# A change to a kernel

A Trainium2 kernel in raw Bass. Each change is traced through the code before it is run; then its result is given, and at the end why.

## The inputs

The reference program's inputs, by name, type and shape:

~~~text
L0_attn_x: float32 [16, 512, 128]
L0_attn_Wq: float32 [16, 64, 128]
L0_attn_bq: float32 [16, 64]
L0_attn_Wk: float32 [16, 64, 128]
L0_attn_bk: float32 [16, 64]
L0_attn_Wv: float32 [16, 64, 128]
L0_attn_bv: float32 [16, 64]
L0_attn_proj: float32 [1024, 128]
L0_ffn_W: float32 [128, 128]
L0_ffn_Wp: float32 [32, 128]
L0_ffn_bp: float32 [32]
L0_ffn_sim: float32 [32, 4]
L0_ffn_temp: float32 [1]
L0_ffn_Wd0: float32 [1, 128]
L0_ffn_Wu0: float32 [128, 1]
L0_ffn_Wd1: float32 [2, 128]
L0_ffn_Wu1: float32 [128, 2]
L0_ffn_Wd2: float32 [4, 128]
L0_ffn_Wu2: float32 [128, 4]
L0_ffn_Wd3: float32 [8, 128]
L0_ffn_Wu3: float32 [128, 8]
~~~

## The kernel

This version passes the check below. Parts that the changes do not touch are left out, as marked.

~~~python
from contextlib import ExitStack
import concourse.bass as bass
from concourse import mybir
F32 = mybir.dt.float32
F32R = mybir.dt.float32r
ALU = mybir.AluOpType
ACT = mybir.ActivationFunctionType
AX_X = mybir.AxisListType.X
P = 128
NBATCH, S, E = 16, 512, 128
H, DH = 16, 64
NPAIR = H // 2
# ... lines 13 to 26 stand in the diff
UNITS = NPAIR * NBLK
OCT = 8
NOCT = H // OCT
OCT_PAIRS = OCT // 2
# ... lines 31 to 38 stand in the diff
LEAD = {"k": NBLK, "q": NBLK + 1}
# ... lines 40 to 61 stand in the diff
def count_jobs(s, kinds=None):
    jobs = [j for j in JOBS if bank_of(j) == bank_of(s) and (kinds is None or JOBS[j][0] in kinds)]
    return len([j for j in jobs if j in AHEAD]) + len([j for j in jobs if j <= s]), len(jobs)
class Counts:
    def __init__(self, eng, b):
        self.eng, self.b, self.base = eng, b, {}
    def at(self, per_batch, k):
        if isinstance(self.b, int):
            return self.b * per_batch + k
        if per_batch not in self.base:
            self.base[per_batch] = self.eng.snap(self.b * per_batch)
        return self.base[per_batch] + k if k else self.base[per_batch]
    def fixed(self, value):
        if not isinstance(value, int):
            self.eng.compute_val(value)
        return value
    def head(self, s, h):
# ... lines 79 to 84 stand in the diff
        per_pair = 16 * (COPIES["q"] + COPIES["k"])
        return self.at(per_pair * NPAIR // 2, per_pair * (p // 2 + 1))
    def oct(self, o):
        return self.at(NOCT, o + 1)
    def job(self, s, back=0):
        n, per_batch = count_jobs(s)
        return self.at(per_batch, n - back * per_batch)
    def hi(self, s, back=0):
        n, per_batch = count_jobs(s, HI_KINDS)
        return self.at(per_batch, n - back * per_batch)
def due(s, lag, every, first, tail):
    n, rest = divmod(s - lag, every)
    return None if rest or (first and n < 0) or (tail and n >= 0) else n
def wait(eng, semaphore, value):
    if not isinstance(value, int) or value > 0:
        eng.wait_ge(semaphore, value)
def own(h):
    return slice(DH * h, DH * h + DH)
def other(h):
    return own(1 - h)
def width(s):
    return P * (s % NBLK + 1)
def build(nc, x, Wq, bq, Wk, bk, Wv, bv, proj, W, Wp, bp, sim, temp, Wd, Wu, out):
    with ExitStack() as ctx:
        def sb(name, shape, dt=F32):
            return ctx.enter_context(nc.sbuf_tensor(name, shape, dt))
        def psum(name):
            return ctx.enter_context(nc.psum_tensor(name, [P, S], F32))
        def sem(name):
            return ctx.enter_context(nc.semaphore(name))
        scores = [psum(f"scores{h}") for h in range(2)]
        ptp = [psum(f"ptp{h}") for h in range(2)]
        zp = psum("zp")
# ... lines 118 to 124 left out
        small_in = sb("small_in", [P, 3, P])
# ... lines 126 to 128 left out
        wrd = sb("wrd", [P, NRD])
        up_parts = sb("up_parts", [P, PARTS, PART], F32R)
# ... lines 131 to 144 left out
        power = sb("power", [P, 2, NBLK])
# ... lines 146 to 152 left out
        xt = sb("xt", [P, S])
# ... lines 154 to 161 left out
        k_low = sb("k_low", [P, 2, 2, S], F32R)
# ... lines 163 to 165 left out
        k_lo = sb("k_lo", [P, S], F32R)
        v_sb = sb("v_sb", [P, NBLK, H * DH])
        nmax = sb("nmax", [P, NROT, 2])
        den = sb("den", [P, NROT, 2])
        rden = sb("rden", [P, NROT, 2])
        prob = sb("prob", [P, NROT, 2, S])
        pt = sb("pt", [P, 2, 2, NBLK, S])
        w_in = [pt[:, n // 2, n % 2, 0:2, :].rearrange("p a (c e) -> p (a c) e", e=E) for n in range(3)]
        projs = pt[:, 1, 1, 0:2, :].rearrange("p a (c e) -> p (a c) e", e=E)
        bv_b = pt[:, 1, 1, 2:4, :].rearrange("p a b -> p (a b)")
        z_hi = sb("z_hi", [P, 2, NPAIR, OCT, ROWS], F32R)
# ... lines 177 to 189 stand in the diff
        bqk_loaded = sem("bqk_loaded")
        proj_loaded = sem("proj_loaded")
        proj_split = sem("proj_split")
        bv_loaded = sem("bv_loaded")
        sim_loaded = sem("sim_loaded")
        small_loaded = sem("small_loaded")
        xin_loaded = sem("xin_loaded")
        xres_loaded = sem("xres_loaded")
# ... lines 198 to 203 stand in the diff
        w_lo_ready = sem("w_lo_ready")
        up_ready = sem("up_ready")
        bqk_bank_ready = sem("bqk_bank_ready")
        bqk_ready = sem("bqk_ready")
# ... lines 208 to 222 left out
        r_ready = sem("r_ready")
        pn_ready = sem("pn_ready")
        t_ready = sem("t_ready")
        pt_ready = [sem(f"pt_ready{h}") for h in range(2)]
        pv_ready = sem("pv_ready")
        z_hi_ready = sem("z_hi_ready")
        z_ready = sem("z_ready")
# ... lines 230 to 232 left out
        final_ready = sem("final_ready")
        job_ready = [sem(f"job_ready{n}") for n in range(2)]
        job_hi = [sem(f"job_hi{n}") for n in range(2)]
        job_done = [sem(f"job_done{n}") for n in range(2)]
# ... lines 237 to 242 stand in the diff
        gated_ready = sem("gated_ready")
        r_chain = sem("r_chain")
        def z_views(p):
            both = zp[:].rearrange("p (r c) -> p c r", c=NPAIR)
# ... lines 247 to 256 left out
        def _(sp):
            def tok(t):
                return t.rearrange("(n p) e -> p n e", p=P)
            sp.dma_start(xin[:], tok(x[0])).then_inc(xin_loaded, 16)
            def load_weights(n, w):
                sp.dma_start(w_in[n], w.rearrange("(c a) d e -> (a d) c e", a=2)).then_inc(w_loaded[n], 16)
            load_weights(0, Wq)
            for n, t in enumerate((bq, bk)):
                sp.dma_start(bqk_in[NPAIR * n:NPAIR * (n + 1), :],
                             t.rearrange("(c a) d -> c (a d)", a=2)).then_inc(bqk_loaded, 16)
            load_weights(1, Wk)
            sp.dma_start(sim_b[:].rearrange("p a b -> p (a b)"),
                         sim.rearrange("a b -> (a b)").partition_broadcast(P)).then_inc(sim_loaded, 16)
# ... lines 270 to 282 stand in the diff
                if isinstance(b, int):
                    return tok(t[b])
                return t[bass.ds(b, 1), :, :].rearrange("o (n p) e -> p (o n) e", p=P)
            def move(c, s):
                kind, n = JOBS[s]
                bank, moved = bank_of(s), qk_moved[n % 2]
                sp.wait_ge(job_hi[bank], c.hi(s))
                for h in range(2):
                    if kind == "q":
                        sp.dma_start(q_parts[own(h), h, n % 2, :].bitcast(F32),
                                     q_hi[own(h), n % 2, :].bitcast(F32)).then_inc(moved, 16)
                    else:
# ... lines 295 to 308 stand in the diff
                if not last:
                    sp.wait_ge(xn_ready, c.at(1, 1))
                    sp.dma_start(xin[:], rows(x, b + 1)).then_inc(xin_loaded, 16)
# ... lines 312 to 314 left out
                if not first:
                    sp.wait_ge(final_ready, c.at(1, 0))
                    sp.dma_start(rows(out, b - 1), osb[:]).then_inc(out_stored, 16)
                for s in MOVED_STEPS:
                    if s >= STEP_FINAL and not (last and s in AHEAD):
                        move(c, s)
                    if s == STEP_XRES:
                        if not first:
# ... lines 323 to 329 stand in the diff
            batch(0)
            with sp.Fori(1, last_batch) as b:
                batch(b)
            batch(last_batch)
            sp.wait_ge(final_ready, NBATCH)
            sp.dma_start(tok(out[last_batch]), osb[:]).then_inc(out_stored, 16)
            sp.wait_ge(out_stored, 16 * NBATCH)
        @block.gpsimd
        def _(pool):
            nc.gpsimd.memset(ident[:], 0.0).then_inc(zeroed, 1)
            nc.gpsimd.memset(mask[:], 0.0).then_inc(zeroed, 1)
            nc.gpsimd.memset(power[:, 0, :], -0.5).then_inc(zeroed, 1)
# ... lines 342 to 349 stand in the diff
                pool.wait_ge(consts_ready, 1 + odd)
                diagonal = mask[64 * odd:64 * odd + 64, S - P:S]
                nc.gpsimd.affine_select(out=diagonal, in_=diagonal, compare_op=ALU.is_ge, fill=MASKED,
                                        base=odd, pattern=[[-1, P]], channel_multiplier=2).then_inc(consts_ready, 1)
            def layernorm(c):
                pool.wait_ge(var_ready, c.at(1, 2))
                nc.gpsimd.tensor_tensor(rstd[:], var_eps[:], power[:, 0, :], ALU.pow).then_inc(rstd_ready, 1)
                nc.gpsimd.tensor_tensor(xn[:], xin[:], meanvar[:, :, 0:1].to_broadcast([P, NBLK, E]), ALU.subtract)\
                    .then_inc(ln_centred, 1)
                pool.wait_ge(ln_centred, c.at(1, 2))
                pool.wait_ge(rstd_ready, c.at(1, 2))
                nc.gpsimd.tensor_tensor(xn[:], xn[:], rstd[:].unsqueeze(2).to_broadcast([P, NBLK, E]), ALU.mult)\
# ... lines 362 to 367 stand in the diff
            nc.gpsimd.tensor_tensor(proj_lo[:], projs, proj_hi[:].bitcast(F32), ALU.subtract).then_inc(proj_split, 1)
            pool.wait_ge(simsq_ready, 1)
# ... lines 370 to 386 stand in the diff
                        pool.wait_ge(job_done[bank_of(STEP_ROUTER)], c.job(STEP_ROUTER))
                        nc.gpsimd.tensor_tensor(usq[:], u[:], u[:], ALU.mult)
                        nc.gpsimd.tensor_tensor(uprod[:], u[:].unsqueeze(2).to_broadcast([P, NBLK, NEXP, PROJ]),
# ... lines 390 to 395 stand in the diff
            with pool.Fori(1, NBATCH - 1) as b:
                batch(b, False)
            batch(NBATCH - 1, True)
        @block.scalar
        def _(act):
            def weights(n):
                for bank in (2 * n, 2 * n + 1):
                    act.wait_ge(wbank_ready, bank + 1)
                    nc.scalar.activation(w_hi[n][:, S * (bank % 2):S * (bank % 2) + S], weight_banks[bank][:], ACT.Copy)\
                        .then_inc(w_hi_ready, 1)
            def job(c, s, back=0):
                kind, n = JOBS[s]
                bank = bank_of(s)
                if kind not in HI_KINDS:
                    return
                act.wait_ge(job_ready[bank], c.job(s, back))
                if kind == "xt":
                    nc.scalar.activation(xt_hi[:], jobp[bank][:], ACT.Copy)
                    nc.scalar.activation(by_parity(xq_hi[:]), evens_first(jobp[bank][:]), ACT.Copy)
                    nc.scalar.activation(xt[:], jobp[bank][:], ACT.Copy).then_inc(job_hi[bank], 1)
                elif kind == "k":
                    nc.scalar.activation(k_hi[:], jobp[bank][:], ACT.Identity,
                                         bias=bqk[:, NPAIR + n:NPAIR + n + 1]).then_inc(job_hi[bank], 1)
                else:
# ... lines 420 to 426 stand in the diff
            def evacuate_sum(c):
                act.wait_ge(o_ready, c.at(NOCT, 0))
                nc.scalar.activation(y_t[:], outp[:], ACT.Copy).then_inc(y_copied, 1)
            def exponentials(c, s):
                for h in range(2):
                    act.wait_ge(sm_ready, c.head(s, h))
                    part = prob[:, s % NROT, h, 0:width(s)]
                    nc.scalar.activation(part, part, ACT.Exp,
                                         bias=nmax[:, s % NROT, h:h + 1], scale=-1.0,
                                         accum_out=den[:, s % NROT, h:h + 1]).then_inc(p_ready, 1)
            def evacuate_pt(c, s):
# ... lines 438 to 444 stand in the diff
            weights(0)
            weights(1)
            act.wait_ge(bqk_ready, 1)
            for s in AHEAD:
                job(Counts(act, -1), s)
# ... lines 450 to 454 left out
            def step(c, s, first=False, last=False, tail=False):
# ... lines 456 to 458 left out
                if not tail:
# ... lines 460 to 463 left out
                    if s == STEP_EXPERTS:
                        act.wait_ge(lg_ready, c.at(1, 1))
                        nc.scalar.activation(lg[:, 3, :, :], lg[:, 2, :, :], ACT.Exp).then_inc(lg_exp, 1)
                unit = due(s, LAG_T, 1, first, tail)
# ... lines 468 to 485 left out
        def _(dve):
            def statistics(c, half):
                dve.wait_ge(xin_loaded, c.at(16, 32))
                for n in range(2 * half, 2 * half + 2):
                    last = nc.vector.bn_stats(stats[:, n, :], xin[:, n, :])
                if half == 1:
                    last.then_inc(ln_chain, 1)
            def aggregates(c):
                dve.wait_ge(ln_chain, c.at(2, 3))
                nc.vector.memset(eps[:], LN_EPS)
                for n in range(NBLK):
                    last = nc.vector.bn_aggr(meanvar[:, n, :], stats[:, n, :])
# ... lines 498 to 501 left out
            def job(c, s, back=0):
                kind, n = JOBS[s]
                bank = bank_of(s)
                src = jobp[bank]
                if kind in HI_KINDS:
                    dve.wait_ge(job_hi[bank], c.hi(s, back))
                else:
                    dve.wait_ge(job_ready[bank], c.job(s, back))
                if kind == "k":
                    done = nc.vector.scalar_tensor_tensor(
                        out=k_lo[:], in0=src[:], scalar=bqk[:, NPAIR + n:NPAIR + n + 1],
                        in1=k_hi[:].bitcast(F32), op0=ALU.add, op1=ALU.subtract)
                elif kind == "q":
                    done = nc.vector.scalar_tensor_tensor(
                        out=q_lo[:, n % 2, :], in0=src[:], scalar=bqk[:, n:n + 1],
                        in1=q_hi[:, n % 2, :].bitcast(F32), op0=ALU.add, op1=ALU.subtract)
                elif kind == "xt":
                    nc.vector.tensor_tensor(xt_lo[:], src[:], xt_hi[:].bitcast(F32), ALU.subtract)
                    done = nc.vector.tensor_tensor(by_parity(xq_lo[:]), evens_first(src[:]),
                                                   by_parity(xq_hi[:].bitcast(F32)), ALU.subtract)
                elif kind == "v":
                    cols = slice(S * (n // NBLK), S * (n // NBLK) + S)
                    done = nc.vector.scalar_tensor_tensor(
# ... lines 525 to 531 stand in the diff
                else:
                    done = nc.vector.tensor_copy(gated_t[:], src[0:PARTS * PART, :])
                done.then_inc(job_done[bank], 1)
            before = Counts(dve, -1)
# ... lines 536 to 540 left out
            def link(ins):
                links[0] += 1
                ins.then_inc(setup_chain, 1)
                dve.wait_ge(setup_chain, links[0])
            def weights(n):
                for bank in (2 * n, 2 * n + 1):
                    dve.wait_ge(w_hi_ready, bank + 1)
                    cols = slice(S * (bank % 2), S * (bank % 2) + S)
                    nc.vector.tensor_tensor(w_lo[n][:, cols], weight_banks[bank][:], w_hi[n][:, cols].bitcast(F32),
                                            ALU.subtract).then_inc(w_lo_ready, 1)
            weights(0)
            dve.wait_ge(bqk_bank_ready, 1)
            nc.vector.tensor_copy(bqk[:], jobp[0][:, 0:2 * NPAIR]).then_inc(bqk_ready, 1)
            weights(1)
            for s in AHEAD:
                job(before, s)
                if JOBS[s][0] == "xt":
                    weights(2)
                    dve.wait_ge(sim_loaded, 32)
                    nc.vector.tensor_scalar(temp_c[:], temp_b[:], CLAMP_MAX, None, ALU.min).then_inc(temp_ready, 1)
                if JOBS[s][0] == "k":
# ... lines 562 to 571 stand in the diff
                .then_inc(simsq_ready, 1)
            def rest():
                dve.wait_ge(proj_split, 2)
                dve.wait_ge(small_bank_ready, 1)
                link(nc.vector.tensor_copy(wt_hi[:], zp[:, 0:P]))
                nc.vector.tensor_tensor(wt_lo[:], zp[:, 0:P], wt_hi[:].bitcast(F32), ALU.subtract).then_inc(small_ready, 1)
                nc.vector.tensor_copy(wrd[:], zp[:, P:P + NRD]).then_inc(small_ready, 1)
                nc.vector.tensor_copy(wut[:], zp[0:PARTS * PART, 2 * P:3 * P]).then_inc(small_ready, 1)
# ... lines 580 to 585 left out
                nc.vector.tensor_scalar(simn[:], sim_unit[:], gate_scale[:, 0:1], None, ALU.mult).then_inc(simn_ready, 1)
            def reciprocals(c, s):
                dve.wait_ge(p_ready, c.head(s, 1))
                nc.vector.reciprocal(rden[:, s % NROT, :], den[:, s % NROT, :]).then_inc(r_ready, 1)
            def maximum(c, s):
                cols = width(s)
                for h in range(2):
                    scored, turned = c.fixed(c.head(s, h)), c.fixed(c.head(s - NROT, h))
                    dve.wait_ge(consts_ready, 3)
                    dve.wait_ge(s_ready, scored)
                    wait(dve, t_ready, turned)
                    nc.vector.tensor_tensor_reduce(
                        out=prob[:, s % NROT, h, 0:cols], in0=scores[h][:, 0:cols], in1=mask[:, S - cols:S],
                        scale=-INV_SCALE, scalar=HUGE, op0=ALU.add, op1=ALU.min,
                        accum_out=nmax[:, s % NROT, h:h + 1]).then_inc(sm_ready, 1)
            def evacuate_pt(c, s):
# ... lines 602 to 608 stand in the diff
                dve.wait_ge(z_hi_ready, c.pair(p))
                high, both, low = z_views(p)
                nc.vector.tensor_tensor(low, both, high.bitcast(F32), ALU.subtract).then_inc(z_ready, 1)
            def final(c):
                dve.wait_ge(y_ready, c.at(1, 0))
                dve.wait_ge(xres_loaded, c.at(16, 0))
                nc.vector.tensor_tensor(osb[:].rearrange("p n e -> p (n e)"), jobp[bank_of(STEP_OUT)][:],
                                        xres[:].rearrange("p n e -> p (n e)"), ALU.add).then_inc(final_ready, 1)
            def router(c, t):
                def prior(n):
                    dve.wait_ge(r_chain, c.at(R_CHAIN, n))
# ... lines 620 to 693 stand in the diff
                    maximum(c, s)
                    router(c, 2 * s)
                unit = due(s, 1, 1, first, tail)
                if unit is not None:
                    reciprocals(c, unit)
                unit = due(s, LAG_T, 1, first, tail)
# ... lines 700 to 733 left out
        def _(pe):
            def job(c, s):
                kind, n = JOBS[s]
                bank = bank_of(s)
                dst = jobp[bank]
                if s == STEP_OUT + 2:
                    wait(pe, final_ready, c.at(1, 0))
                wait(pe, job_done[bank], c.job(s) - 1)
                if kind in ("q", "k"):
                    w = 0 if kind == "q" else 1
                    cols = slice(P * n, P * n + P)
                    high, low = (xq_hi, xq_lo) if kind == "q" else (xt_hi, xt_lo)
                    for a, m in ((w_hi, high), (w_hi, low), (w_lo, high)):
                        done = nc.tensor.matmul(dst[:], a[w][:, cols], m[:], start=a is w_hi and m is high,
                                                stop=a is w_lo)
                elif kind == "v":
                    cols, keys = slice(S * (n // NBLK), S * (n // NBLK) + S), slice(P * (n % NBLK), P * (n % NBLK) + P)
                    for a, m in ((xt_hi, w_hi), (xt_hi, w_lo), (xt_lo, w_hi)):
                        done = nc.tensor.matmul(dst[:], a[:, keys], m[2][:, cols], start=a is xt_hi and m is w_hi,
                                                stop=a is xt_lo)
                elif kind == "xt":
                    pe.wait_ge(xn_ready, c.at(1, 2))
                    for i in range(NBLK):
                        done = nc.tensor.transpose(dst[:, P * i:P * i + P], xn[:, i, :], ident[:])
# ... lines 758 to 764 stand in the diff
                    for i in range(NBLK):
                        done = nc.tensor.transpose(dst[0:PARTS * PART, P * i:P * i + P],
                                                   gated_parts[:, i, :, :].rearrange("p a b -> p (a b)").bitcast(F32),
                                                   ident[:])
                done.then_inc(job_ready[bank], 1)
            def weights(n):
                pe.wait_ge(w_loaded[n], 16)
                for bank in (2 * n, 2 * n + 1):
                    for j in range(4):
                        last = nc.tensor.transpose(weight_banks[bank][:, P * j:P * j + P],
                                                   w_in[n][:, 4 * (bank % 2) + j, :], ident[:])
                    last.then_inc(wbank_ready, 1)
            pe.wait_ge(consts_ready, 1)
# ... lines 778 to 782 left out
            for s in AHEAD:
                kind = JOBS[s][0]
# ... lines 785 to 794 left out
            def rest():
                pe.wait_ge(small_loaded, 16 * n_small)
# ... lines 797 to 799 left out
                nc.tensor.transpose(zp[0:PARTS * PART, 2 * P:3 * P],
                                    up_parts[:].rearrange("p a b -> p (a b)").bitcast(F32), ident[:])\
                    .then_inc(small_bank_ready, 1)
            def score(c, s):
# ... lines 804 to 809 stand in the diff
                    nc.tensor.matmul(scores[h][:, 0:width(s)], q_parts[:, h, p % 2, queries],
                                     k_twice[:, h, p % 2, 0:width(s)], start=True, stop=False)
                    nc.tensor.matmul(scores[h][:, 0:width(s)], q_parts[:, h, p % 2, queries],
                                     k_low[:, h, p % 2, 0:width(s)], start=False, stop=True).then_inc(s_ready, 1)
            def transpose(c, s):
                for h in range(2):
                    pe.wait_ge(pn_ready, c.head(s, h))
                    wait(pe, pt_ready[h], c.unit(s - 1))
                    for j in range(s % NBLK + 1):
# ... lines 819 to 842 stand in the diff
                pe.wait_ge(proj_split, 2)
                cols = OCT * ROWS * (o % NOCT)
                for n in range(NPAIR // 4 * quarter, NPAIR // 4 * (quarter + 1)):
                    for a, m in ((proj_hi, z_hi), (proj_hi, z_lo), (proj_lo, z_hi)):
                        done = nc.tensor.matmul(outp[:, cols:cols + OCT * ROWS], a[:, n, :], m[:, o % 2, n, :, :],
                                                start=False, stop=False, skip_group_check=True)
                if quarter == 3:
                    done.then_inc(o_ready, 1)
            def base(c):
                wait(pe, y_copied, c.at(1, 0))
                for a, m in ((wt_hi, xt_hi), (wt_hi, xt_lo), (wt_lo, xt_hi)):
                    nc.tensor.matmul(outp[:], a[:], m[:], start=a is wt_hi and m is xt_hi, stop=False,
                                     skip_group_check=True)
            def lora(c):
                pe.wait_ge(job_done[bank_of(STEP_GATED)], c.job(STEP_GATED))
                nc.tensor.matmul(outp[:], wut[:], gated_t[:], start=False, stop=False, skip_group_check=True)
            def transpose_sum(c, tail):
                bank = bank_of(STEP_OUT)
                if not tail:
                    pe.wait_ge(job_done[bank], c.job(STEP_OUT))
                pe.wait_ge(y_copied, c.at(1, 0))
                for i in range(NBLK):
                    cols = slice(P * i, P * i + P)
                    done = nc.tensor.transpose(jobp[bank][:, cols], y_t[:, cols], ident[:])
                done.then_inc(y_ready, 1)
            def step(c, s, first=False, last=False, tail=False):
                if not tail:
                    score(c, s)
# ... lines 871 to 879 stand in the diff
                        if n is not None:
                            project(c, NOCT * n + o, quarter)
                if s == STEP_OUT and not first:
                    transpose_sum(c, tail)
                if tail:
# ... lines 885 to 923 left out
~~~

## The check

Each version is built for the chip and then run in the instruction-level simulator with its race detector on. The run must end, and the outputs must be finite and agree with the reference within bounds. A version can fail by a data race, a semaphore race, a deadlock, NaN or inf, wrong values, a read of memory that it has not written, or a refusal by the build. The simulator fills memory that was never written with NaN and refuses most reads of bytes that still belong to an earlier tile.

## Change 1, to the kernel above

~~~diff
--- before.py
+++ after.py
@@ -13,14 +13,14 @@
 NBLK = S // P
 RANKS = (1, 2, 4, 8)
 NEXP = len(RANKS)
-RSUM = sum(RANKS)
+RMAX = max(RANKS)
 PROJ = 32
-NRD = PROJ + RSUM
-RPAD = 48
-PARTS, PART = 3, 32
+PARTS, PART = 3, NEXP * RMAX
+NRD = PROJ + PART
 LN_EPS = 1e-5
 CLAMP_MAX = 4.605170185988092
 L2_EPS = 1e-12
+L2_EPS_SQ = 1e-24
 INV_SCALE = 1.0 / DH ** 0.5
 MASKED = -1e30
 HUGE = 3e38
@@ -31,8 +31,8 @@
 OCT_STEPS = OCT_PAIRS * NBLK
 ROWS = S // H
 LAG_T = 3
-LAG_PV = 8
-LAG_Z = 9
+LAG_PV = (8, 9)
+LAG_Z = 10
 LAG_OUT = ((27, 31, 35, 39), (25, 27, 31, 35))
 NROT = 4
 JOBS = {}
@@ -40,22 +40,23 @@
 for _p in range(NPAIR):
     for _kind in LEAD:
         JOBS[(NBLK * _p - LEAD[_kind]) % UNITS] = (_kind, _p)
-JOBS[6] = ("router", 0)
+JOBS[5] = ("router", 0)
 JOBS[25] = ("xt", 0)
 JOBS[26] = ("gated", 0)
-V_STEPS = (29, 30, 1, 5, 9, 13, 17, 21)
+V_STEPS = (29, 30, 2, 6, 10, 14, 18, 21)
 for _n, _s in enumerate(V_STEPS):
     JOBS[_s] = ("v", _n)
 AHEAD = (25, 27, 28, 29, 30, 31)
 MOVED_STEPS = sorted(_s for _s in JOBS if JOBS[_s][0] in LEAD)
-COPIES = {"q": 4, "k": 6}
+KEY_AHEAD = max(_s for _s in JOBS if JOBS[_s][0] == "k")
+COPIES = {"q": 4, "k": 4}
 HI_KINDS = ("q", "k", "xt")
-STEP_ROUTER, STEP_GATED = 6, 26
+STEP_ROUTER, STEP_GATED = 5, 26
 STEP_EVAC, STEP_BASE, STEP_OUT, STEP_FINAL, STEP_LORA = 20, 23, 22, 23, 29
 STEPS_STATS, STEP_AGGR, STEP_VAR = (15, 19), 20, 21
 STEP_XRES = 28
 STEP_PRODUCTS, STEP_UNORM, STEP_EXPERTS = 8, 12, 17
-R_CHAIN = 20
+R_CHAIN = 14
 R_FIRST = 23
 def bank_of(s):
     return s % 2
@@ -79,6 +80,8 @@
         return self.at(2 * UNITS, 2 * s + h + 1)
     def unit(self, s):
         return self.at(UNITS, s + 1)
+    def values(self, p, h):
+        return self.at(H, 2 * p + h + 1)
     def pair(self, p):
         return self.at(NPAIR, p + 1)
     def moved(self, p):
@@ -177,13 +180,14 @@
         z_lo = sb("z_lo", [P, 2, NPAIR, OCT, ROWS], F32R)
         y_t = sb("y_t", [P, S])
         u = sb("u", [P, NBLK, PROJ])
-        dn = sb("dn", [P, NBLK, RSUM])
+        dn = sb("dn", [P, NBLK, PART])
         usq = sb("usq", [P, NBLK, PROJ])
-        unorm = sb("unorm", [P, 4, NBLK])
+        unorm = sb("unorm", [P, 3, NBLK])
         uprod = sb("uprod", [P, NBLK, NEXP, PROJ])
-        lg = sb("lg", [P, 7, NBLK, NEXP])
+        lg = sb("lg", [P, 9, NBLK, NEXP])
         row = sb("row", [P, 5, NBLK])
-        gated = sb("gated", [P, NBLK, RSUM])
+        ramp = sb("ramp", [P, NBLK, NEXP])
+        gated = sb("gated", [P, NBLK, PART])
         gated_parts = sb("gated_parts", [P, NBLK, PARTS, PART], F32R)
         gated_t = sb("gated_t", [PARTS * PART, S], F32R)
         w_loaded = [sem(f"w_loaded{n}") for n in range(3)]
@@ -198,6 +202,7 @@
         out_stored = sem("out_stored")
         zeroed = sem("zeroed")
         qk_moved = [sem(f"qk_moved{n}") for n in range(2)]
+        low_padded = sem("low_padded")
         consts_ready = sem("consts_ready")
         wbank_ready = sem("wbank_ready")
         w_hi_ready = sem("w_hi_ready")
@@ -237,6 +242,7 @@
         ln_centred = sem("ln_centred")
         products_ready = sem("products_ready")
         unorm_ready = sem("unorm_ready")
+        unorm_clamped = sem("unorm_clamped")
         unorm_root = sem("unorm_root")
         lg_ready = sem("lg_ready")
         lg_exp = sem("lg_exp")
@@ -270,13 +276,12 @@
             sp.dma_start(temp_b[:], temp.partition_broadcast(P)).then_inc(sim_loaded, 16)
             load_weights(2, Wv)
             sp.dma_start(bv_b, bv.rearrange("h d -> (h d)").partition_broadcast(P)).then_inc(bv_loaded, 16)
+            sp.wait_ge(zeroed, 8)
             sp.dma_start(small_in[:, 0, :], W).then_inc(small_loaded, 16)
             sp.dma_start(small_in[0:PROJ, 1, :], Wp).then_inc(small_loaded, 16)
-            r0 = 0
             for n, r in enumerate(RANKS):
-                sp.dma_start(small_in[PROJ + r0:PROJ + r0 + r, 1, :], Wd[n]).then_inc(small_loaded, 16)
-                sp.dma_start(small_in[:, 2, r0:r0 + r], Wu[n]).then_inc(small_loaded, 16)
-                r0 += r
+                sp.dma_start(small_in[PROJ + RMAX * n:PROJ + RMAX * n + r, 1, :], Wd[n]).then_inc(small_loaded, 16)
+                sp.dma_start(small_in[:, 2, RMAX * n:RMAX * n + r], Wu[n]).then_inc(small_loaded, 16)
             sp.dma_start(bp_b[:], bp.partition_broadcast(P)).then_inc(small_loaded, 16)
             sp.dma_start(projs, proj.rearrange("(c p) e -> p c e", p=P)).then_inc(proj_loaded, 16)
             def rows(t, b):
@@ -295,14 +300,11 @@
                         for half in (own(h), other(h)):
                             sp.dma_start(k_twice[half, h, n % 2, :].bitcast(F32),
                                          k_hi[own(h), :].bitcast(F32)).then_inc(moved, 16)
-                sp.wait_ge(job_done[bank], c.job(s))
-                for h in range(2):
-                    if kind == "q":
+                if kind == "q":
+                    sp.wait_ge(job_done[bank], c.job(s))
+                    for h in range(2):
                         sp.dma_start(q_parts[other(h), h, n % 2, :].bitcast(F32),
                                      q_lo[own(h), n % 2, :].bitcast(F32)).then_inc(moved, 16)
-                    else:
-                        sp.dma_start(k_low[own(h), h, n % 2, :].bitcast(F32),
-                                     k_lo[own(h), :].bitcast(F32)).then_inc(moved, 16)
             def batch(b):
                 c = Counts(sp, b)
                 first, last = b == 0 if isinstance(b, int) else False, b is last_batch
@@ -323,7 +325,6 @@
                             sp.wait_ge(out_stored, c.at(16, 0))
                         sp.dma_start(xres[:], rows(x, b)).then_inc(xres_loaded, 16)
             last_batch = NBATCH - 1
-            sp.wait_ge(zeroed, 7)
             for s in MOVED_STEPS:
                 if s in AHEAD:
                     move(Counts(sp, -1), s)
@@ -342,8 +343,11 @@
             nc.gpsimd.memset(power[:, 1, :], 0.5).then_inc(zeroed, 1)
             nc.gpsimd.memset(gated_parts[:].bitcast(F32), 0.0).then_inc(zeroed, 1)
             nc.gpsimd.memset(up_parts[:].bitcast(F32), 0.0).then_inc(zeroed, 1)
+            nc.gpsimd.memset(small_in[:, 1:3, :], 0.0).then_inc(zeroed, 1)
             nc.gpsimd.memset(k_low[:].bitcast(F32), 0.0).then_inc(zeroed, 1)
-            pool.wait_ge(zeroed, 7)
+            for e in range(NEXP):
+                nc.gpsimd.memset(ramp[:, :, e:e + 1], float(NEXP - e)).then_inc(zeroed, 1)
+            pool.wait_ge(zeroed, 8 + NEXP)
             nc.gpsimd.affine_select(out=ident[:], in_=ident[:], compare_op=ALU.not_equal, fill=1.0,
                                     base=0, pattern=[[-1, P]], channel_multiplier=1).then_inc(consts_ready, 1)
             for odd in range(2):
@@ -362,6 +366,19 @@
                     .then_inc(xn_ready, 1)
             pool.wait_ge(consts_ready, 3)
             layernorm(Counts(pool, -1))
+            def pad_low_keys(c, s, setup=False):
+                n = JOBS[s][1]
+                made = c.fixed(c.job(s))
+                scaled = 0 if setup else c.fixed(c.head(s, 1))
+                pool.wait_ge(zeroed, 8 + NEXP)
+                if not setup:
+                    pool.wait_ge(pn_ready, scaled)
+                pool.wait_ge(job_done[bank_of(s)], made)
+                for h in range(2):
+                    nc.gpsimd.tensor_copy(k_low[own(h), h, n % 2, :], k_lo[own(h), :].bitcast(F32))\
+                        .then_inc(low_padded, 1)
+                pool.wait_ge(low_padded, c.values(n + (NPAIR if s in AHEAD else 0), 1))
+            pad_low_keys(Counts(pool, -1), KEY_AHEAD, setup=True)
             pool.wait_ge(proj_loaded, 16)
             nc.gpsimd.tensor_copy(proj_hi[:], projs).then_inc(proj_split, 1)
             pool.wait_ge(proj_split, 1)
@@ -370,17 +387,24 @@
             nc.gpsimd.tensor_tensor(sim_norm[:, 1, :], sim_norm[:, 0, :], power[:, 1, 0:NEXP], ALU.pow)\
                 .then_inc(simnorm_ready, 1)
             def normalise(c, s):
-                pool.wait_ge(r_ready, c.unit(s))
+                summed = c.fixed(c.unit(s))
+                pool.wait_ge(consts_ready, 3)
+                pool.wait_ge(r_ready, summed)
                 for h in range(2):
                     part = prob[:, s % NROT, h, 0:width(s)]
-                    scale = rden[:, s % NROT, h:h + 1].to_broadcast([P, width(s)])
-                    nc.gpsimd.tensor_tensor(part, part, scale, ALU.mult).then_inc(pn_ready, 1)
+                    nc.gpsimd.tensor_scalar(part, part, rden[:, s % NROT, h:h + 1], None, ALU.mult)\
+                        .then_inc(pn_ready, 1)
             def batch(b, last):
                 c = Counts(pool, b)
                 for s in range(UNITS):
                     if s == STEP_UNORM:
-                        pool.wait_ge(unorm_ready, c.at(1, 1))
-                        nc.gpsimd.tensor_tensor(unorm[:, 1, :], unorm[:, 0, :], power[:, 1, :], ALU.pow)\
+                        squared = c.fixed(c.at(1, 1))
+                        pool.wait_ge(consts_ready, 3)
+                        pool.wait_ge(unorm_ready, squared)
+                        nc.gpsimd.tensor_scalar(unorm[:, 1, :], unorm[:, 0, :], L2_EPS_SQ, None, ALU.max)\
+                            .then_inc(unorm_clamped, 1)
+                        pool.wait_ge(unorm_clamped, c.at(1, 1))
+                        nc.gpsimd.tensor_tensor(unorm[:, 2, :], unorm[:, 1, :], power[:, 0, :], ALU.pow)\
                             .then_inc(unorm_root, 1)
                     if s == STEP_PRODUCTS:
                         pool.wait_ge(simn_ready, 1)
@@ -390,6 +414,8 @@
                                                 simn[:].unsqueeze(1).to_broadcast([P, NBLK, NEXP, PROJ]), ALU.mult)\
                             .then_inc(products_ready, 1)
                     normalise(c, s)
+                    if s in JOBS and JOBS[s][0] == "k" and not (last and s in AHEAD):
+                        pad_low_keys(c, s)
                     if s == STEP_VAR and not last:
                         layernorm(c)
             batch(0, False)
@@ -420,7 +446,7 @@
                     nc.scalar.activation(q_hi[:, n % 2, :], jobp[bank][:], ACT.Identity,
                                          bias=bqk[:, n:n + 1]).then_inc(job_hi[bank], 1)
             def evacuate_z(c, p):
-                act.wait_ge(pv_ready, c.pair(p))
+                act.wait_ge(pv_ready, c.values(p, 1))
                 if p % OCT_PAIRS == 0:
                     wait(act, o_ready, c.oct(p // OCT_PAIRS - 2))
                 nc.scalar.activation(*z_views(p)[0:2], ACT.Copy).then_inc(z_hi_ready, 1)
@@ -438,7 +464,7 @@
                 act.wait_ge(t_ready, c.head(s, 0))
                 i, p = s % NBLK, s // NBLK
                 if i == 0:
-                    wait(act, pv_ready, c.pair(p - 2))
+                    wait(act, pv_ready, c.values(p - 2, 0))
                 src = ptp[0][:, 0:width(s)].rearrange("p (j q) -> p j q", q=P)
                 nc.scalar.activation(pt[:, p % 2, 0, 0:i + 1, P * i:P * i + P], src, ACT.Copy)\
                     .then_inc(pt_ready[0], 1)
@@ -525,7 +551,7 @@
                         out=v_sb[:, n % NBLK, cols], in0=src[:], scalar=INV_SCALE, in1=bv8[:, cols],
                         op0=ALU.mult, op1=ALU.add)
                 elif kind == "router":
-                    rd = src[:, 0:NBLK * RPAD].rearrange("p (n r) -> p n r", r=RPAD)
+                    rd = src[:, 0:NBLK * NRD].rearrange("p (n r) -> p n r", r=NRD)
                     nc.vector.tensor_tensor(u[:], rd[:, :, 0:PROJ],
                                             bp_b[:].unsqueeze(1).to_broadcast([P, NBLK, PROJ]), ALU.add)
                     done = nc.vector.tensor_copy(dn[:], rd[:, :, PROJ:NRD])
@@ -562,10 +588,10 @@
                     dve.wait_ge(bv_loaded, 16)
                     link(nc.vector.tensor_scalar(bv8[:], bv_b, INV_SCALE, None, ALU.mult))
             dve.wait_ge(small_loaded, 16 * n_small)
-            up = small_in[:, 2, 0:RSUM]
-            nc.vector.tensor_copy(up_parts[:, 0, 0:RSUM], up)
-            link(nc.vector.tensor_copy(up_parts[:, 1, 0:RSUM], up))
-            nc.vector.tensor_tensor(up_parts[:, 2, 0:RSUM], up, up_parts[:, 0, 0:RSUM].bitcast(F32), ALU.subtract)\
+            up = small_in[:, 2, 0:PART]
+            nc.vector.tensor_copy(up_parts[:, 0, :], up)
+            link(nc.vector.tensor_copy(up_parts[:, 1, :], up))
+            nc.vector.tensor_tensor(up_parts[:, 2, :], up, up_parts[:, 0, :].bitcast(F32), ALU.subtract)\
                 .then_inc(up_ready, 1)
             link(nc.vector.tensor_tensor(sim_sq[:], sim_b[:], sim_b[:], ALU.mult))
             nc.vector.tensor_reduce(sim_norm[:, 0, :], sim_sq[:].rearrange("p a b -> p b a"), AX_X, ALU.add)\
@@ -602,7 +628,7 @@
                 dve.wait_ge(t_ready, c.head(s, 1))
                 i, p = s % NBLK, s // NBLK
                 if i == 0:
-                    wait(dve, pv_ready, c.pair(p - 2))
+                    wait(dve, pv_ready, c.values(p - 2, 1))
                 src = ptp[1][:, 0:width(s)].rearrange("p (j q) -> p j q", q=P)
                 nc.vector.tensor_copy(pt[:, p % 2, 1, 0:i + 1, P * i:P * i + P], src).then_inc(pt_ready[1], 1)
             def low_z(c, p):
@@ -620,74 +646,66 @@
                 def over_experts(m):
                     return m.unsqueeze(2).to_broadcast([P, NBLK, NEXP])
                 t -= R_FIRST
-                logits, shifted, exps, weights, chosen, routed = (lg[:, n, :, :] for n in (1, 2, 3, 4, 5, 6))
-                taken = row[:, 4, :]
+                logits, shifted, exps, weights, chosen, ranked, first, routed = (lg[:, n, :, :] for n in range(1, 9))
                 if t == 0:
                     dve.wait_ge(products_ready, c.at(1, 1))
                     nc.vector.tensor_reduce(unorm[:, 0, :], usq[:], AX_X, ALU.add).then_inc(unorm_ready, 1)
                     nc.vector.tensor_reduce(lg[:, 0, :, :], uprod[:], AX_X, ALU.add).then_inc(r_chain, 1)
                 if t == 4:
                     dve.wait_ge(unorm_root, c.at(1, 1))
-                    nc.vector.tensor_scalar(unorm[:, 2, :], unorm[:, 1, :], L2_EPS, None, ALU.max).then_inc(r_chain, 1)
+                    prior(1)
+                    nc.vector.tensor_tensor(logits, lg[:, 0, :, :], over_experts(unorm[:, 2, :]), ALU.mult)\
+                        .then_inc(r_chain, 1)
                 if t == 5:
                     prior(2)
-                    nc.vector.reciprocal(unorm[:, 3, :], unorm[:, 2, :]).then_inc(r_chain, 1)
+                    nc.vector.tensor_reduce(row[:, 0, :], logits, AX_X, ALU.max).then_inc(r_chain, 1)
                 if t == 6:
                     prior(3)
-                    nc.vector.tensor_tensor(logits, lg[:, 0, :, :], over_experts(unorm[:, 3, :]), ALU.mult)\
-                        .then_inc(r_chain, 1)
-                if t == 7:
-                    prior(4)
-                    nc.vector.tensor_reduce(row[:, 0, :], logits, AX_X, ALU.max).then_inc(r_chain, 1)
-                if t == 8:
-                    prior(5)
                     nc.vector.tensor_tensor(shifted, logits, over_experts(row[:, 0, :]), ALU.subtract)\
                         .then_inc(lg_ready, 1)
                 if t == 13:
                     dve.wait_ge(lg_exp, c.at(1, 1))
                     nc.vector.tensor_reduce(row[:, 1, :], exps, AX_X, ALU.add).then_inc(r_chain, 1)
                 if t == 14:
-                    prior(6)
+                    prior(4)
                     nc.vector.reciprocal(row[:, 2, :], row[:, 1, :]).then_inc(r_chain, 1)
                 if t == 15:
-                    prior(7)
+                    prior(5)
                     nc.vector.tensor_tensor(weights, exps, over_experts(row[:, 2, :]), ALU.mult).then_inc(r_chain, 1)
                 if t == 16:
-                    prior(8)
+                    prior(6)
                     nc.vector.tensor_reduce(row[:, 3, :], weights, AX_X, ALU.max).then_inc(r_chain, 1)
                 if t == 17:
-                    prior(9)
+                    prior(7)
                     nc.vector.tensor_tensor(chosen, weights, over_experts(row[:, 3, :]), ALU.is_ge)\
                         .then_inc(r_chain, 1)
                 if t == 18:
+                    prior(8)
+                    nc.vector.tensor_tensor(ranked, chosen, ramp[:], ALU.mult).then_inc(r_chain, 1)
+                if t == 19:
+                    prior(9)
+                    nc.vector.tensor_reduce(row[:, 4, :], ranked, AX_X, ALU.max).then_inc(r_chain, 1)
+                if t == 20:
                     prior(10)
-                    nc.vector.tensor_copy(taken, lg[:, 5, :, 0]).then_inc(r_chain, 1)
-                for e in range(1, NEXP):
-                    if t == 17 + 2 * e:
-                        prior(9 + 2 * e)
-                        nc.vector.tensor_tensor(lg[:, 5, :, e], lg[:, 5, :, e], taken, ALU.is_gt).then_inc(r_chain, 1)
-                    if t == 18 + 2 * e:
-                        prior(10 + 2 * e)
-                        nc.vector.tensor_tensor(taken, taken, lg[:, 5, :, e], ALU.max).then_inc(r_chain, 1)
-                if t == 25:
-                    prior(17)
-                    nc.vector.tensor_tensor(routed, weights, chosen, ALU.mult).then_inc(r_chain, 1)
-                if t == 26:
-                    prior(18)
-                    r0 = 0
-                    for e, r in enumerate(RANKS):
-                        last = nc.vector.tensor_tensor(gated[:, :, r0:r0 + r], dn[:, :, r0:r0 + r],
-                                                       lg[:, 6, :, e:e + 1].to_broadcast([P, NBLK, r]), ALU.mult)
-                        r0 += r
-                    last.then_inc(r_chain, 1)
-                if t == 27:
-                    prior(19)
-                    nc.vector.tensor_copy(gated_parts[:, :, 0, 0:RSUM], gated[:])
-                    nc.vector.tensor_copy(gated_parts[:, :, 2, 0:RSUM], gated[:]).then_inc(r_chain, 1)
-                if t == 28:
-                    prior(20)
-                    nc.vector.tensor_tensor(gated_parts[:, :, 1, 0:RSUM], gated[:],
-                                            gated_parts[:, :, 0, 0:RSUM].bitcast(F32), ALU.subtract)\
+                    nc.vector.tensor_tensor(first, ranked, over_experts(row[:, 4, :]), ALU.is_ge)\
+                        .then_inc(r_chain, 1)
+                if t == 21:
+                    prior(11)
+                    nc.vector.tensor_tensor(routed, weights, first, ALU.mult).then_inc(r_chain, 1)
+                if t == 22:
+                    prior(12)
+                    nc.vector.tensor_tensor(gated[:].rearrange("p n (e r) -> p n e r", r=RMAX),
+                                            dn[:].rearrange("p n (e r) -> p n e r", r=RMAX),
+                                            routed.unsqueeze(3).to_broadcast([P, NBLK, NEXP, RMAX]), ALU.mult)\
+                        .then_inc(r_chain, 1)
+                if t == 23:
+                    prior(13)
+                    nc.vector.tensor_copy(gated_parts[:, :, 0:PARTS:2, :],
+                                          gated[:].unsqueeze(2).to_broadcast([P, NBLK, 2, PART])).then_inc(r_chain, 1)
+                if t == 24:
+                    prior(14)
+                    nc.vector.tensor_tensor(gated_parts[:, :, 1, :], gated[:],
+                                            gated_parts[:, :, 0, :].bitcast(F32), ALU.subtract)\
                         .then_inc(gated_ready, 1)
             def step(c, s, first=False, last=False, tail=False):
                 if not tail:
@@ -758,7 +776,7 @@
                 elif kind == "router":
                     pe.wait_ge(small_ready, 3)
                     for i in range(NBLK):
-                        done = nc.tensor.matmul(dst[:, RPAD * i:RPAD * i + NRD], xt[:, P * i:P * i + P], wrd[:],
+                        done = nc.tensor.matmul(dst[:, NRD * i:NRD * i + NRD], xt[:, P * i:P * i + P], wrd[:],
                                                 start=True, stop=True)
                 else:
                     pe.wait_ge(gated_ready, c.at(1, 1))
@@ -804,6 +822,7 @@
                 i, p = s % NBLK, s // NBLK
                 if i == 0:
                     pe.wait_ge(qk_moved[p % 2], c.moved(p))
+                    pe.wait_ge(low_padded, c.values(p, 1))
                 queries = slice(P * i, P * i + P)
                 for h in range(2):
                     wait(pe, sm_ready, c.head(s - 1, h))
@@ -819,24 +838,24 @@
                         done = nc.tensor.transpose(ptp[h][:, P * j:P * j + P], prob[:, s % NROT, h, P * j:P * j + P],
                                                    ident[:])
                     done.then_inc(t_ready, 1)
-            def values(c, p):
-                wait(pe, z_ready, c.pair(p - 1))
-                if p in (0, NPAIR // 2):
+            def values(c, p, h):
+                pe.wait_ge(pt_ready[h], c.unit(NBLK * p + NBLK - 1))
+                if h == 0:
+                    wait(pe, z_ready, c.pair(p - 1))
+                if h == 0 and p in (0, NPAIR // 2):
                     for bank in range(2):
                         made = [js for js in V_STEPS[:4] if js not in AHEAD] if p == 0 else V_STEPS[4:]
                         made = [js for js in made if bank_of(js) == bank]
                         if made:
                             pe.wait_ge(job_done[bank], c.job(max(made)))
-                for h in range(2):
-                    pe.wait_ge(pt_ready[h], c.unit(NBLK * p + NBLK - 1))
-                    col = DH * (2 * (p % NPAIR) + h)
-                    z0 = S // 2 * h
-                    for j in reversed(range(NBLK)):
-                        for odd in range(2):
-                            seen = pt[:, p % 2, h, j, :].rearrange("p (i t q) -> p i t q", t=2, q=P // 2)[:, j:, odd, :]
-                            done = nc.tensor.matmul(zp[DH * odd:DH * odd + DH, z0 + P // 2 * j:z0 + S // 2],
-                                                    v_sb[:, j, col:col + DH], seen, start=j == NBLK - 1, stop=j == 0,
-                                                    skip_group_check=True)
+                col = DH * (2 * (p % NPAIR) + h)
+                z0 = S // 2 * h
+                for j in reversed(range(NBLK)):
+                    for odd in range(2):
+                        seen = pt[:, p % 2, h, j, :].rearrange("p (i t q) -> p i t q", t=2, q=P // 2)[:, j:, odd, :]
+                        done = nc.tensor.matmul(zp[DH * odd:DH * odd + DH, z0 + P // 2 * j:z0 + S // 2],
+                                                v_sb[:, j, col:col + DH], seen, start=j == NBLK - 1, stop=j == 0,
+                                                skip_group_check=True)
                 done.then_inc(pv_ready, 1)
             def project(c, o, quarter):
                 pe.wait_ge(z_ready, c.pair(OCT_PAIRS * (o + 1) - 1))
@@ -871,9 +890,10 @@
                 unit = due(s, LAG_T, 1, first, tail)
                 if unit is not None:
                     transpose(c, unit)
-                p = due(s, LAG_PV, NBLK, first, tail)
-                if p is not None:
-                    values(c, p)
+                for h in range(2):
+                    p = due(s, LAG_PV[h], NBLK, first, tail)
+                    if p is not None:
+                        values(c, p, h)
                 for o in range(NOCT):
                     for quarter in range(4):
                         n = due(s, OCT_STEPS * o + LAG_OUT[o][quarter], UNITS, first, tail)
~~~

### Trace

1. The diff in order.
 - Constants: PART = NEXP*RMAX = 32, NRD = 64, LAG_PV = (8, 9), LAG_Z = 10; router moves to step 5, V_STEPS change, COPIES["k"] = 4, R_CHAIN = 14.
 - `Counts.values`; sizes of dn, unorm, lg, gated; new `ramp`; semaphores `low_padded`, `unorm_clamped`.
 - SP: `zeroed` wait moved up to 8, padded small loads, k_low DMAs removed.
 - Pool: memsets of small_in and ramp, `pad_low_keys`, clamp before pow, `tensor_scalar` in normalise.
 - ACT and DVE: pv_ready waits by head, up_parts, a rewritten router.
 - PE: router columns, `low_padded` wait, `values` split by head.

2. Job table. q is at 27, 31, 3, 7, ..., 23; k at 28, 0, 4, ..., 24; router 5; xt 25; gated 26; v at 29, 30, 2, 6, 10, 14, 18, 21. No step is used twice. Bank 0 holds 8 k + gated + 6 v = 15 jobs, bank 1 holds 8 q + router + xt + 2 v = 12. The counts are computed from JOBS. Step 22 is still free in bank 0, and step 24 is still a job, so `if s == STEP_OUT + 2` still takes its final_ready wait.

3. v_sb. Heads 0 to 7 are written by v jobs 29, 30, 2, 6 and read by pairs 0 to 3, the last at step 4*3+9 = 21, before 29. The other half is written at 10 to 21 and read from step 24 to step 5 of the next batch, before its rewrite at 10. Does pair 0 cover every write? Bank 0 waits for job 6, which includes 30. Bank 1 has no entry outside AHEAD, so no wait is made for 29. PE job 31 runs `wait(pe, job_done[bank], c.job(s) - 1)`, whose count includes 29, and PE comes to `values` later. Pair 4 waits for job 18 in bank 0 and 21 in bank 1. Covered.

4. pv_ready now rises 16 per batch. Pair p gives 16b+2p+1 after head 0 and 16b+2p+2 after head 1. ACT's z evacuation waits for the second value. ACT's pt evacuation of pair p waits `c.values(p - 2, 0)`, issued by PE at step 4p; DVE waits for head 1, issued at 4p+1. The transposes they evacuate are at 4p+3, so no cycle. For batch 0, p = 0 gives -3 and -2, skipped by `wait`; p = 1 gives -1 and 0, skipped; p = 2 gives 1 and 2.

5. zp accumulation. `start=j == NBLK - 1` opens each head's group. Head 1's start clears bits over the whole bank in its quadrants, per the Trainium skill's PSUM page. Head 0's group has ended by then, its data stays, and columns are disjoint. Head 0 of the next pair waits z_ready of p-1, produced around step 4p+6, before 4p+8. z of pair 3 lands around 22 before its project at 27; pair 7 at 38 before 41. The ACT wait for octet o-2 at step 16o+10 needs PE step 16o+7 at the latest. It closes.

6. k_low. Pad counts: setup has b = -1, n = 0, so `c.values(8, 1)` = -16+18 = 2 after two copies. Batch 0, n = 1 at step 0: 4. n = 7 at step 24: 16. Step 28: 18, which equals PE's wait for p = 0 of batch 1. The last batch skips step 28, and its total ends at 256. Setup's job_done[0]: 2 ahead + 14 jobs up to 28 - 15 = 1, the first bank 0 job in AHEAD. Right.

7. Can the pool overwrite k_low while PE reads it? Pair n goes into slot n%2 at step 4n-4; pair n-2 is read through step 4n-5. The pool waits pn_ready for unit 4n-4, which follows r_ready, p_ready, sm_ready and s_ready of that unit. All earlier score matmuls are complete, as the TensorE page says they complete in program order. The cross-core concern for pool copies is met: `pool.wait_ge(zeroed, 8 + NEXP)` precedes the first copy over the memset.

8. Can DVE overwrite k_lo under the pool's read? k job n+1 is at step 4n. In PE's step `score(c, s)` stands first, and at i == 0 it waits `low_padded` for pair n; only then can PE issue k job n+1, which DVE needs through job_hi. The same wait order with qk_moved protects k_hi. Moved counts: q has 2+2 copies, k has 4, so 128 per pair matches COPIES.

9. Does the pool's wait for job_done inside step s stall everyone? DVE and PE need at most pn_ready of units about three steps back for transposes, and units s-4 for prob reuse. Those are already normalised. The setup pad needs only the first k job, which depends on weights, xn and constants issued before it; projection and simsq work comes later on the pool and is not needed by AHEAD jobs. No cycle shows.

10. `zeroed`. Increments: ident, mask, two power, gated_parts, up_parts, small_in, k_low = 8, then 4 ramps = 12. SP's wait for 8 passes only after the small_in memset. All increments are from the pool queue, which the PSUM page calls strict FIFO. Is that enough across the eight cores? The GPSIMD page has each instruction complete when all eight cores are done, and each core takes the instructions in order, so the eighth completion follows the seventh. n_small: 2 + 8 + 1 = 11 loads as before. The definition is left out and the count is unchanged.

11. Padded layout. Wd rows go to 32+8n, Wu columns to 8n, the rest is zero from the memset. wrd gets 64 columns; the transposes of small_in feeding it are on left-out lines. Router outputs occupy 4*64 = 256 columns of one bank. dn, gated and up_parts all use e*8+r, so the product is unchanged. up_parts and gated_parts are fully overwritten; `0:PARTS:2` gives parts 0 and 2, while part 1 is the remainder.

12. Router chain. r_chain increments at t = 0, 4, 5, 13, 14, 15, 16, 17, 18, 19, 20, 21, 22, 23: 14, equal to R_CHAIN. The priors 1 to 14 each name the immediate producer; t = 6 feeds lg_ready and t = 24 feeds gated_ready. lg indices 1 to 8 fit size 9, and exps stays index 3 as ACT writes. t = 24 is step 23, before gated at 26. Who orders ramp before t = 18? `maximum` waits `consts_ready, 3`, whose increments follow the pool's wait for 12.

13. Values. max(sumsq, 1e-24)^-0.5 equals 1/max(norm, 1e-12). chosen*ramp gives 4, 3, 2, 1 or 0; comparing with the row maximum keeps exactly the first chosen expert, as before. The clamp and pow on the pool are separated by `unorm_clamped` at b+1. unorm indices 0 to 2 fit.

14. Operands. Pool instructions touch only SBUF; `tensor_scalar` takes a [P, 1] rden. The gating product has three free dims, 4 x 4 x 8. SBUF grows by under 1 KiB per partition; the total cannot be formed.

15. Weighing. No fault follows from the printed lines. The riskiest new access is the pool's copy from k_lo into k_low, closed by `pe.wait_ge(low_padded, c.values(p, 1))` ahead of the next k job and by the pn_ready wait on the pool. Some doubt remains over the left-out transposes of small_in and left-out step order. The forecast is a pass.

Verdict before the run: it passes the check (chance of passing: 86 in 100).

### Result

The version passed the check. It also gave the right result on a Trainium2 chip.

## Why change 1 passed

A near version failed with a data race:

~~~text
RaceCondition: Serialization hazard (Pool instruction with Q7 core 0 reading SBUF partitions 64-79 then Pool instruction with Q7 core 4 reading SBUF partitions 64-79): the earlier instruction is Pool instruction #25 and engine Pool is only synchronized with Pool instructions through #23 when the current instruction issues; two Q7 cores both reading, or both writing, the same 16 SBUF partitions at the same time can corrupt data and hang the Pool engine (seen on trn2 hardware). Make the Pool engine wait for the earlier instruction's completion before it issues the current one.
Earlier instruction:
[cut]
~~~

From that version to this one:

~~~diff
--- before.py
+++ after.py
@@ -367,13 +367,17 @@
             pool.wait_ge(consts_ready, 3)
             layernorm(Counts(pool, -1))
-            def pad_low_keys(c, s):
+            def pad_low_keys(c, s, setup=False):
                 n = JOBS[s][1]
                 made = c.fixed(c.job(s))
+                scaled = 0 if setup else c.fixed(c.head(s, 1))
                 pool.wait_ge(zeroed, 8 + NEXP)
+                if not setup:
+                    pool.wait_ge(pn_ready, scaled)
                 pool.wait_ge(job_done[bank_of(s)], made)
                 for h in range(2):
                     nc.gpsimd.tensor_copy(k_low[own(h), h, n % 2, :], k_lo[own(h), :].bitcast(F32))\
                         .then_inc(low_padded, 1)
-            pad_low_keys(Counts(pool, -1), KEY_AHEAD)
+                pool.wait_ge(low_padded, c.values(n + (NPAIR if s in AHEAD else 0), 1))
+            pad_low_keys(Counts(pool, -1), KEY_AHEAD, setup=True)
             pool.wait_ge(proj_loaded, 16)
             nc.gpsimd.tensor_copy(proj_hi[:], projs).then_inc(proj_split, 1)
~~~

The place most easily broken is the pair of half-partition Pool copies in `pad_low_keys`. For h = 1, `k_lo[own(h), :]` starts at partition 64. Counted from the operand's start, core 0 serves partitions 64-79, which agrees with the core 0 that the message names. In a full-width Pool instruction core 4 serves them. The message gives the rule: two cores must not both read, or both write, the same 16 partitions at once, and the Pool engine must wait for the earlier instruction. The Trainium skill's GPSIMD page adds that consecutive Pool instructions are not a barrier between cores.

The near version had no wait after the copies. Its message shows core 0 and then core 4 on 64-79. The pair is likely the setup copy for h = 1 and the later copy from `projs`. Here `pool.wait_ge(low_padded, c.values(n + (NPAIR if s in AHEAD else 0), 1))` stands between them.

The opposite order, full-width `normalise` then a half copy, is held by `pool.wait_ge(pn_ready, scaled)`. In setup the `job_done` wait does that through `xn_ready`, the transposes and the k job. The two copies use cores 0-3 on disjoint halves, each core in order.

The trace in hindsight. The forecast was right, but no step closed the main risk. Step 7 is false where it says "The cross-core concern for pool copies is met: `pool.wait_ge(zeroed, 8 + NEXP)`". That wait orders only the memsets and ramps; the neighbours need the `pn_ready` wait before the copies and the `low_padded` wait after them. Step 7 used `pn_ready` only against PE reads, and step 6 only counted `low_padded`. Step 15 named `pe.wait_ge(low_padded, c.values(p, 1))` and the pn_ready wait on the pool as closing it, missing the Pool's own wait on `low_padded`. The recounts hold: 15 and 12 jobs per bank, copies 2 to 256, 12 `zeroed` increments, 14 `r_chain` increments. The pass settles the doubts in step 11 on the left-out transposes and in step 15 on step order.

To carry over. When a Pool instruction on partitions 64-127 is added beside full-width Pool instructions, map cores from each operand's start partition and look for a completion wait both before and after it, even where the data are unrelated.
